# Image-prompt cross-attention followed by self-attention, cross-attention and feed-forward layers

A Trainium2 kernel in raw Bass, and a series of changes to it. Each change is traced through the code, then its result is given.

The kernel runs a first attention over text and image-prompt tokens in `QT` blocks of ten steps (two batches by five groups of four heads), then three layer norms, each in front of a further stage: a self-attention over ten head pairs, a cross-attention over ten head pairs, and a feed-forward layer. SP loads inputs and weights, Pool spreads and splits weights and copies tails, the PE multiplies and transposes into eight PSUM banks, ScalarE takes exponentials and evacuates, and VectorE takes maxima, residuals and norms. In the first attention small rings are reused, five slots of `P0` and two of `PT0`, guarded by counting semaphores such as `p0_ready`, `u0_ready` and `u0_taken`. In the later attentions banks 6 and 7 are shared by several kinds of product, and `shared` computes the `misc` and `taken` counts that hand each bank over. Beside tensors of the common `stack` such as `X`, SBUF tensors come from separate stacks, `first` for the first attention and `attn` for the self-attention, with the use `out_3` marking the passage from one to the other.

## The inputs

The reference program's inputs, by name, type and shape:

~~~text
x: float32 [2, 512, 160]
ctx_2048: float32 [2, 154, 256]
fside_S_0: float32 [512]
L0_xattn_W_q: float32 [160, 160]
L0_xattn_W_k: float32 [256, 160]
L0_xattn_W_v: float32 [256, 160]
L0_xattn_W_k_ip: float32 [256, 160]
L0_xattn_W_v_ip: float32 [256, 160]
L0_xattn_W_out: float32 [160, 160]
L0_xattn_b_out: float32 [160]
L1_xattn_a1_wq: float32 [160, 1280]
L1_xattn_a1_wk: float32 [160, 1280]
L1_xattn_a1_wv: float32 [160, 1280]
L1_xattn_a1_wo: float32 [1280, 160]
L1_xattn_a1_bo: float32 [160]
L1_xattn_a2_wq: float32 [160, 1280]
L1_xattn_a2_wk: float32 [256, 1280]
L1_xattn_a2_wv: float32 [256, 1280]
L1_xattn_a2_wo: float32 [1280, 160]
L1_xattn_a2_bo: float32 [160]
L1_xattn_ff_w1: float32 [160, 1280]
L1_xattn_ff_b1: float32 [1280]
L1_xattn_ff_w2: float32 [640, 160]
L1_xattn_ff_b2: float32 [160]
L1_xattn_ln1_g: float32 [160]
L1_xattn_ln1_b: float32 [160]
L1_xattn_ln2_g: float32 [160]
L1_xattn_ln2_b: float32 [160]
L1_xattn_ln3_g: float32 [160]
L1_xattn_ln3_b: float32 [160]
~~~

## The kernel

This version passes the check below. Parts that the changes do not touch are left out, as marked.

~~~python
import concourse.bass as bass
from concourse import mybir
from contextlib import ExitStack
B, S, C = 2, 512, 160
T, E = 154, 256
NIP = 4
TT = T - NIP
HEADS = 20
P = 128
QT = S // P
NT = B * QT
N = B * S
CT = C - P
KC = S // P
EC = E // P
D0 = C // HEADS
D1 = 64
PAIRS = HEADS // 2
G4 = HEADS // 4
FF = 4 * C
FCH = FF // P
TXTAIL = TT - P
TTAIL = T - P
PW = 160
RHS = TT + D0 + NIP
RHT = TXTAIL + D0 + NIP
ST = 2 + D0 + NIP + NIP
STEPS0 = B * G4
EPS_NORM = 1e-12
EPS_LN = 1e-5
TINY = 1e-30
SEM_SCALE = 0.5
def cross_attention_block_kernel(nc, A, out):
    F32, F32R = mybir.dt.float32, mybir.dt.float32r
    ALU = mybir.AluOpType
    ACT = mybir.ActivationFunctionType
    AX = mybir.AxisListType
    x, ctx_in = A["x"], A["ctx_2048"]
    with ExitStack() as stack:
        def sb(name, shape, dt=F32):
            return stack.enter_context(nc.sbuf_tensor(name, shape, dt))
        def sem(name):
            return stack.enter_context(nc.semaphore(name))
        bank01 = stack.enter_context(nc.psum_tensor("bank01", [P, 2, 512], F32))
        bank23 = stack.enter_context(nc.psum_tensor("bank23", [P, 2, 512], F32))
        bank45 = stack.enter_context(nc.psum_tensor("bank45", [P, 2, 512], F32))
        bank67 = stack.enter_context(nc.psum_tensor("bank67", [P, 2, 512], F32))
        bank = [t[:, k, :] for t in (bank01, bank23, bank45, bank67) for k in range(2)]
        ident = sb("ident", [P, P])
        X = sb("X", [P, NT, C])
# ... lines 51 to 61 left out
        def sb0(name, shape, dt=F32):
            return first.enter_context(nc.sbuf_tensor(name, shape, dt))
# ... lines 64 to 91 left out
        FT = sb0("FT", [4 * HEADS, N])
        TX = sb0("TX", [P, NT, HEADS, D0])
# ... lines 94 to 118 left out
        def sba(name, shape, dt=F32R):
            return attn.enter_context(nc.sbuf_tensor(name, shape, dt))
# ... lines 121 to 148 left out
        USES = [("cT0", "act"), ("cT1", "act"), ("ipT", "dve"),
# ... lines 150 to 160 left out
        def make(pe, name):
            k = index[name]
            if k >= 8:
                taken(pe, USES[k - 8][0])
            return bank[k % 8]
        def taken(eng, name):
            eng.wait_ge(by_act if USES[index[name]][1] == "act" else by_dve, count[name])
        def made(eng, name):
            eng.wait_ge(ps_ready, index[name] + 1)
            return bank[index[name] % 8]
# ... lines 171 to 182 left out
        def reach(eng, sem_, n):
            if isinstance(n, int) and n <= 0:
                return
            eng.wait_ge(sem_, n)
        def sweep(eng, total, body):
            body(0)
            with eng.Fori(1, total - 1) as i:
                body(i)
            body(total - 1)
        def inside(i, k, per, total):
            return not isinstance(i, int) or 0 <= i * per + k < total
        UNITS = B * PAIRS
        MISC = [[("k", 1, 6), ("q", 1, 7), ("v", 1, 6), ("sums", -1, 7), ("outa", -1, 6), ("outb", -1, 7)],
                [("v", 1, 6), ("outa", -1, 7), ("outb", -1, 6), ("k", 2, 7), ("q", 2, 6), ("sums", 0, 7)]]
        def shared(a, i, v, kind):
            b6 = {n: bk for n, _, bk in MISC[a]}[kind]
            def exact(u):
                n = 0
                for w_ in range(-2, u + 1):
                    for name, rel, bk in MISC[a]:
                        if 0 <= w_ + rel < UNITS and bk == b6:
                            n += 1
                        if w_ == u and name == kind:
                            break
                return n
            if isinstance(i, int):
                return b6, exact(B * i + v)
            return b6, i * 6 + (exact(B * 2 + v) - 12)
        def use(pe, a, i, v, kind):
            bk, n = shared(a, i, v, kind)
            reach(pe, at[a][f"taken{bk}"], n - 1)
            return bank[bk]
        def finish(a, kind, ins):
            ins.then_inc(at[a][f"misc{ {n: bk for n, _, bk in MISC[a]}[kind] }"], 1)
        def arrived(eng, a, i, v, kind):
            bk, n = shared(a, i, v, kind)
            reach(eng, at[a][f"misc{bk}"], n)
            return bank[bk]
        def take(a, kind, ins):
            ins.then_inc(at[a][f"taken{ {n: bk for n, _, bk in MISC[a]}[kind] }"], 1)
        def gone(eng, a, i, v, kind):
            bk, n = shared(a, i, v, kind)
            reach(eng, at[a][f"taken{bk}"], n)
        W_IN = [("L0_xattn_W_k", 0), ("L0_xattn_W_k_ip", 1), ("L0_xattn_W_v", 2), ("L0_xattn_W_v_ip", 3)]
        SMALL = 3 * 2 * 4 + 4 + 2
        @block.sync
        def _(sp):
            for b in range(B):
                sp.dma_start(cm[:, b, :], ctx_in[b, 0:P, :]).then_inc(loaded_ctx, 16)
                sp.dma_start(ct[:, b, :], ctx_in[b, P:T, :]).then_inc(loaded_ctx, 16)
                sp.dma_start(ipn[b * NIP:(b + 1) * NIP, :], ctx_in[b, TT:T, :]).then_inc(loaded_ctx, 16)
            sp.dma_start(X[:, :, :], x.rearrange("b (t p) c -> p (b t) c", p=P)).then_inc(loaded_x, 16)
            for name, k in W_IN:
# ... lines 236 to 240 left out
            for k in range(3):
                for j, v in enumerate(("g", "b")):
                    col = A[f"L1_xattn_ln{k + 1}_{v}"].rearrange("(c a) -> c a", a=1)
                    sp.dma_start(gcol[:, 4 * k + j:4 * k + j + 1], col[0:P, :]).then_inc(loaded_small, 16)
                    for rep in range(3):
                        sp.dma_start(gcol[rep * CT:(rep + 1) * CT, 4 * k + 2 + j:4 * k + 3 + j], col[P:C, :])\
                            .then_inc(loaded_small, 16)
            for k, v in enumerate(("L0_xattn_b_out", "L1_xattn_a1_bo", "L1_xattn_a2_bo", "L1_xattn_ff_b2")):
                sp.dma_start(brow[:, k, :], A[v].rearrange("(a c) -> a c", a=1).broadcast_to([P, C]))\
                    .then_inc(loaded_small, 16)
            sp.dma_start(b1col[:, :], A["L1_xattn_ff_b1"].rearrange("(c p) -> p c", p=P),
                         allow_slow_non_contiguous=True).then_inc(loaded_small, 16)
            sp.dma_start(smask[:, :], A["fside_S_0"].rearrange("(t p) -> p t", p=P),
                         allow_slow_non_contiguous=True).then_inc(loaded_small, 16)
            taken(sp, "out_3")
            def load_pair(i, a):
                q, pre = at[a], ("a1", "a2")[a]
                if a == 0:
                    reach(sp, q["w"], i * 12)
                else:
                    reach(sp, q["wv"], i * 2)
                for n in ("q", "k", "v"):
                    src = A[f"L1_xattn_{pre}_w{n}"]
                    sp.dma_start(raw[n][:, :], src[0:P, bass.ds(i * P, P)]).then_inc(q["raw"], 16)
                    if src.shape[0] == E:
                        sp.dma_start(rawt[n][:, :], src[P:E, bass.ds(i * P, P)]).then_inc(q["raw"], 16)
                    else:
                        for k in range(3):
                            sp.dma_start(rawt[n][k * CT:(k + 1) * CT, :], src[P:C, bass.ds(i * P, P)])\
                                .then_inc(q["raw"], 16)
                reach(sp, q["wo"], i)
                sp.dma_start(raw["o"][:, :], A[f"L1_xattn_{pre}_wo"][bass.ds(i * P, P), :])\
                    .then_inc(q["rawo"], 16)
            sweep(sp, PAIRS, lambda i: load_pair(i, 0))
            sp.wait_ge(at[0]["w"], 12 * PAIRS)
            sp.wait_ge(at[0]["wo"], PAIRS)
            load_pair(0, 1)
            sp.wait_ge(xn_ready, 2)
            ff1 = A["L1_xattn_ff_w1"]
            sp.dma_start(f1raw[:, :], ff1[0:P, :]).then_inc(ff_raw, 16)
            for k in range(3):
                sp.dma_start(f1rawt[k * CT:(k + 1) * CT, :], ff1[P:C, :]).then_inc(ff_raw, 16)
            sp.dma_start(f2w[:, :, :], A["L1_xattn_ff_w2"].rearrange("(c p) n -> p c n", p=P)).then_inc(ff_raw, 16)
            with sp.Fori(1, PAIRS) as i:
                load_pair(i, 1)
            rows = out.rearrange("b (t p) c -> p (b t) c", p=P)
            for k, t in enumerate(range(0, NT, 3)):
                n = min(3, NT - t)
                sp.wait_ge(x_final, k + 1)
                sp.dma_start(rows[:, t:t + n, :], X[:, t:t + n, :]).then_inc(stored, 16)
            sp.wait_ge(stored, 16 * 3)
        @block.gpsimd
        def _(pool):
            steps = 0
            def hold(sem_, value):
                if isinstance(value, int) and value <= 0:
                    return
                pool.wait_ge(sem_, value)
                pool.sem_inc(pool_held, 1)
            def link(ins):
                nonlocal steps
                steps += 1
                ins.then_inc(pool_step, 1)
                pool.wait_ge(pool_step, steps)
# ... lines 305 to 307 left out
            pool.memset(GVt[:, :, :, :, :], 0.0).then_inc(pool_step, 1)
            pool.memset(P0[:, :, :, TT:PW], 0.0).then_inc(pool_step, 1)
            pool.memset(cT4[:, :, :, :, :], 0.0).then_inc(pool_step, 1)
            pool.memset(wqe[:, :, :], 0.0).then_inc(pool_step, 1)
# ... lines 312 to 320 left out
            pool.affine_select(out=bm, in_=bm, compare_op=ALU.is_ge, fill=0.0, base=NIP - 1,
                               pattern=[[NIP, HEADS], [0, D0]], channel_multiplier=-1).then_inc(masks_ready, 1)
            pool.wait_ge(loaded_w0, 16 * 8)
            for dst, src in [(wqe[:, :, 0:24], wq0[:, :]), (wqet[:, :, 0:24], wq0t[:, :])] + [
                    (wke[:, k, c, :, 0:24], wkv0[:, k, c, :]) for k in range(2) for c in range(EC)]:
                rows = src.shape[0]
                pool.tensor_copy(dst.rearrange("p h (r d) -> p h r d", r=3),
                                 src.rearrange("p (h r d) -> p h r d", r=1, d=D0)
                                 .broadcast_to([rows, HEADS, 3, D0])).then_inc(spread_ready, 1)
            taken(pool, "cT1")
            for c in range(EC):
                pool.tensor_copy(ipR[:, c, :, :, :], cT[:, c, :, TT:T].rearrange("p b (h n) -> p b h n", h=1)
                                 .broadcast_to([P, B, HEADS, NIP])).then_inc(ip_ready, 1)
            for c in range(EC):
                for b in range(B):
                    pool.tensor_copy(cT4[:, c, b, :, 0:TTAIL],
                                     cT[:, c, b, P:T].rearrange("p (j n) -> p j n", j=1)
                                     .broadcast_to([P, 4, TTAIL])).then_inc(ip_ready, 1)
            def queries0(i, n):
                if inside(i, 0, 1, QT):
                    if not isinstance(i, int) or i > 0:
                        hold(s0_ready, (i - 1) * STEPS0 + n + 1)
                    b, g = n // G4, n % G4
                    pool.tensor_copy(qs0[:, b, g, :], QT0[:, g, bass.ds(i * P + b * S, P)]).then_inc(q0_ready, 1)
            def tails0(i, k):
                if inside(i, k, STEPS0, QT * STEPS0):
                    hold(p0_ready, i * STEPS0 + k + 1)
                    hold(t0_ready, i * STEPS0 + k - 1)
                    pool.tensor_copy(P0t[:, k % 2, :, :], P0[:, k % STEPS0 % 5, :, P:PW]).then_inc(p0t_ready, 1)
            def save0(i, b):
                if inside(i, 0, 1, QT):
                    hold(u0_taken, i * 2 * STEPS0 + 2 * (b + 1) * G4)
                    t = bass.ds(i + b * QT, 1)
                    pool.tensor_copy(sta[:, t, :, 0:1], st0[:, b:b + 1, :, 0:1]).then_inc(st0_saved, 1)
                    pool.tensor_copy(sta[:, t, :, 1:2], den0[:, b:b + 1, :].rearrange("p b (h o) -> p b h o", o=1))\
                        .then_inc(st0_saved, 1)
                    pool.tensor_copy(sta[:, t, :, 2:ST], st0[:, b:b + 1, :, 2:ST]).then_inc(st0_saved, 1)
            def first_block(i):
                for k in range(STEPS0):
                    tails0(i, k + 2)
                    if k == 0:
                        save0(i - 1, 1)
                    if k == 5:
                        save0(i, 0)
                    queries0(i + 1, k)
            taken(pool, f"Q0_{G4 - 1}_{B - 1}")
            for n in range(STEPS0):
                queries0(0, n)
            tails0(0, 0)
            tails0(0, 1)
            sweep(pool, QT, first_block)
            save0(QT - 1, 1)
            pool.wait_ge(loaded_small, 16 * SMALL)
            taken(pool, "x_t1")
            pool.tensor_tensor(X[:, :, :], X[:, :, :], brow[:, 0:1, :].broadcast_to([P, NT, C]), ALU.add)\
                .then_inc(bias_added, 1)
            taken(pool, "out_3")
            for t in (kL[:, :, :, :].bitcast(F32), vH[:, :, :, :, :].bitcast(F32), vL[:, :, :, :, :].bitcast(F32),
                      k2H[:, :, :, :].bitcast(F32), k2L[:, :, :, :].bitcast(F32), vZ2[:, :, :, :],
                      vZ2t[:, :, :, :], P2[:, :, :, T:PW]):
                pool.memset(t, 0.0).then_inc(zeroed, 1)
            def after_norm(k):
                pool.wait_ge(xn_ready, k + 1)
                pool.tensor_copy(XN3[:, :, :, :], XN[:, :, P:C].rearrange("p t (o c) -> p t o c", o=1)
                                 .broadcast_to([P, NT, 3, CT])).then_inc(xn3_ready, 1)
                pool.tensor_tensor(X[:, :, :], X[:, :, :], brow[:, k + 1:k + 2, :].broadcast_to([P, NT, C]),
                                   ALU.add).then_inc(bias_added, 1)
            def split_weights(names, q, before):
                for n in names:
                    pool.tensor_copy(wh[n][:, :], raw[n][:, :]).then_inc(q["w"], 1)
                    pool.tensor_copy(w3[n][:, :], rawt[n][0:3 * CT, :]).then_inc(q["w"], 1)
                hold(q["w"], before + 2 * len(names))
                for n in names:
                    pool.tensor_tensor(wl[n][:, :], raw[n][:, :], wh[n][:, :].bitcast(F32), ALU.subtract)\
                        .then_inc(q["w"], 1)
                    r = slice(0, CT)
                    pool.tensor_tensor(w3[n][r, :], rawt[n][r, :], w3[n][r, :].bitcast(F32), ALU.subtract)\
                        .then_inc(q["w"], 1)
# ... lines 399 to 409 left out
            after_norm(0)
            def weights1(i):
                if inside(i, 0, 1, PAIRS):
                    hold(q["raw"], i * 192 + 192)
                    if not isinstance(i, int) or i > 0:
                        bk, n = shared(0, i - 1, 0, "v")
                        hold(q[f"misc{bk}"], n)
                    split_weights(("q", "k", "v"), q, i * 12)
            def copy_keys(i, v):
                if not inside(i, v, B, UNITS):
                    return
                hold(q["rsp"], i * B + v - 1)
                hold(q["w"], 12 if v == 0 else 0)
                i, b = (i + 1, 0) if v == 2 else (i, v)
                hold(q["kh"], i * B + b + 1)
                pool.tensor_copy(kS[64:P, b, 0, :], kS[0:64, b, 0, :]).then_inc(q["kc"], 1)
                hold(q["kc"], i * 4 + 2 * b + 1)
                pool.tensor_copy(kS[0:64, b, 1, :], kS[64:P, b, 1, :]).then_inc(q["kc"], 1)
                hold(q["kc"], i * 4 + 2 * b + 2)
            def self_attention(i):
                copy_keys(i, 1)
                weights1(i + 1)
                spread(0, i, 0)
                copy_keys(i, 2)
                spread(0, i, 1)
# ... lines 435 to 449 left out
            def value_weights2(i):
                if inside(i, 0, 1, PAIRS):
                    hold(r["raw"], i * 128 + 128)
                    if not isinstance(i, int) or i > 0:
                        bk, n = shared(1, i - 1, 0, "v")
                        hold(r[f"misc{bk}"], n)
                    for c, src in enumerate((raw, rawt)):
                        pool.tensor_copy(cwv[:, c, :], src["v"][:, :]).then_inc(r["wv"], 1)
            def tails2(i, k):
                if inside(i, k, 4, 4 * PAIRS):
                    hold(r["p"], i * 8 + 2 * k + 2)
                    hold(r["t"], i * 4 + k - 1)
                    pool.tensor_copy(P2t[:, k % 2, :, :], P2[:, k % 2, :, P:PW]).then_inc(r["pt"], 1)
# ... lines 463 to 498 left out
        def _(act):
            def copy(out_, in_, **kw):
                return act.activation(out_, in_, ACT.Copy, **kw)
            act.wait_ge(square_ready, 1)
# ... lines 503 to 506 left out
            for h in range(B):
                copy(nTm[:, h * S:(h + 1) * S], made(act, f"x_m{h}")).then_inc(by_act, 1)
            for n, (name, _) in enumerate([u for u in USES if u[0][:3] in ("K0_", "Q0_")]):
                if n >= 2:
                    taken(act, [u[0] for u in USES if u[0][:3] in ("K0_", "Q0_")][n - 2])
                cols = B * T if name[0] == "K" else 512
                copy(hi0[:, n % 2, 0:cols], made(act, name)[:, 0:cols],
                     scale=1.0 if name[0] == "K" else D0 ** -0.5).then_inc(hi_ready, 1)
            for b in range(B):
                ps = made(act, f"GV_{b}")
                copy(GV[:, b, :, 0:P], ps[:, 0:P].rearrange("p (h t) -> p h t", h=1).broadcast_to([P, HEADS, P]))
                copy(GV[:, b, :, P:TT], ps[:, P:TT].rearrange("p (h t) -> p h t", h=1)
                     .broadcast_to([P, HEADS, TXTAIL]), scale=2.0)
                copy(GV[:, b, :, TT:TT + D0], ps[:, TT:TT + C].rearrange("p (h d) -> p h d", d=D0))
                copy(GV[:, b, :, TT + D0:RHS], ps[:, TT + C:TT + C + NIP].rearrange("p (h n) -> p h n", h=1)
                     .broadcast_to([P, HEADS, NIP])).then_inc(by_act, 1)
            def exps0(i, k):
                if not inside(i, k, STEPS0, QT * STEPS0):
                    return
                v, g = k // G4, k % G4
                reach(act, m0_ready, i * STEPS0 + k + 1)
                reach(act, u0_taken, i * 2 * STEPS0 + 2 * k - 8)
                if g == 0:
                    reach(act, st0_saved, i * 6 + 3 * v - 3)
                for j in range(4):
                    ins = act.activation(P0[:, k % 5, j, 0:TT],
                                         (bank01, bank23)[k % 2][:, j // 2, j % 2 * T:j % 2 * T + TT],
                                         ACT.Exp, bias=nmax0[:, k % 5, j:j + 1],
                                         accum_out=den0[:, v % B, 4 * g + j:4 * g + j + 1])
                ins.then_inc(p0_ready, 1)
            def evac0(i, k):
                if not inside(i, k, STEPS0, QT * STEPS0):
                    return
                reach(act, t0_ready, i * STEPS0 + k + 1)
                reach(act, u0_ready, i * 2 * STEPS0 + 2 * k - 2)
                copy(PT0[:, k % 2, :, :], bank45[:, 0, :].rearrange("p (j s) -> p j s", j=4))
                copy(PT0t[:, k % 2, :], bank45[:, 1, 0:P]).then_inc(pt0_ready, 1)
            def first_block(i):
                for k in range(STEPS0):
                    exps0(i, k + 2)
                    evac0(i, k + 1)
            exps0(0, 0)
            exps0(0, 1)
            evac0(0, 0)
            sweep(act, QT, first_block)
            act.wait_ge(square_ready, 2)
            act.activation(h1[:, :, :], h3[:, :, :], ACT.Sqrt).then_inc(root_ready, 1)
            act.wait_ge(f_ready, 1)
            act.activation(f2[:, :, :, :], f1[:, :, :, :], ACT.Exp).then_inc(fe_ready, 1)
            for h in range(B):
                copy(FT[:, h * S:(h + 1) * S], made(act, f"F_{h}")[0:4 * HEADS, :]).then_inc(by_act, 1)
            for h in range(B):
                copy(OTm[:, h * S:(h + 1) * S], made(act, f"O_m{h}")).then_inc(by_act, 1)
            for h in range(B):
                copy(OTt[:, h * S:(h + 1) * S], made(act, f"O_t{h}")[0:CT, :]).then_inc(by_act, 1)
            def norm_out(n):
                act.wait_ge(square_ready, n + 2)
# ... lines 564 to 575 left out
            def out_weights(a, i, v):
                q = at[a]
                reach(act, q["rawo"], i * 16 + 16)
                if not isinstance(i, int) or i > 0:
                    arrived(act, a, i, v, "outb")
                copy(wo[:, :], raw["o"][:, :]).then_inc(q["wo"], 1)
            def spread_sums(a, i, v):
                unit = i * B + v + (0 if a == 1 else -1)
                ps = arrived(act, a, i, v, "sums")
                reach(act, at[a]["o"], unit)
                take(a, "sums", copy(rbs[:, :], ps))
            norm_out(1)
            q = at[0]
            def high1(i, v, kind):
                if not inside(i, v + 1, B, UNITS):
                    return
                b = (v + 1) % B
                ps = arrived(act, 0, i, v, kind)
                if kind == "k":
                    copy(kS[0:64, b, 0, :], ps[0:64, :])
                    copy(kS[64:P, b, 1, :], ps[64:P, :]).then_inc(q["kh"], 1)
                elif kind == "q":
                    copy(qS[0:64, b, 0, :], ps[0:64, :], scale=D1 ** -0.5)
                    copy(qS[64:P, b, 1, :], ps[64:P, :], scale=D1 ** -0.5).then_inc(q["qh"], 1)
                else:
                    reach(act, q["pv"], i * 16 + 8 * v)
                    ps = ps.rearrange("p (k d) -> p k d", k=KC)
                    copy(vH[:, b, 0, :, 0:64], ps[:, :, 0:64])
                    copy(vH[:, b, 1, :, 64:P], ps[:, :, 64:P]).then_inc(q["vh"], 1)
            def exp1(i, k):
                if not inside(i, k, 16, 16 * PAIRS):
                    return
                reach(act, q["m"], i * 16 + k + 1)
# ... lines 609 to 615 left out
            def high_p(i, k):
                reach(act, q["t"], i * 16 + k + 1)
                reach(act, q["pv"], i * 16 + k - 3)
                copy(pH[:, k % 4, :], bank[2 + k % 2]).then_inc(q["ph"], 1)
            def self_attention(i):
                for k in range(16):
# ... lines 622 to 655 left out
            def high2(i, v, kind):
                if not inside(i, v + 2, B, UNITS):
                    return
                b = v % B
                ps = arrived(act, 1, i, v, kind)
                if kind == "k":
                    copy(k2H[0:64, b, 0, :], ps[0:64, 0:T])
                    copy(k2H[64:P, b, 1, :], ps[64:P, 0:T]).then_inc(r["kh"], 1)
                else:
                    copy(q2H[:, b, :], ps, scale=D1 ** -0.5).then_inc(r["qh"], 1)
            def cross_attention(i):
                for k in range(4):
                    exps2(i, k + 2)
                    if k % 2:
                        high2(i, k // 2, "k")
                        high2(i, k // 2, "q")
                        if k == 1:
                            out_weights(1, i, 0)
                        spread_sums(1, i, k // 2)
# ... lines 675 to 689 left out
        def _(dve):
            steps = 0
            def link(ins):
                nonlocal steps
                steps += 1
                ins.then_inc(dve_step, 1)
                dve.wait_ge(dve_step, steps)
# ... lines 697 to 712 left out
            for h in range(B):
                dve.tensor_copy(nTt[0:CT, h * S:(h + 1) * S], made(dve, f"x_t{h}")[0:CT, :]).then_inc(by_dve, 1)
            for n, (name, _) in enumerate([u for u in USES if u[0][:3] in ("K0_", "Q0_")]):
                ps = made(dve, name)
# ... lines 717 to 747 left out
            for b in range(B):
                dve.tensor_tensor(VB0[:, b, :], made(dve, f"VB_{b}")[0:4 * HEADS, 0:C], bmask[:, :], ALU.mult)\
                    .then_inc(by_dve, 1)
            def max0(i, k):
                if not inside(i, k, STEPS0, QT * STEPS0):
                    return
                v, g = k // G4, k % G4
                sc = (bank01, bank23)[k % 2][:, :, 0:2 * T].rearrange("p k (j t) -> p k j t", j=2)
                reach(dve, s0_ready, i * STEPS0 + k + 1)
                if g == 0:
                    reach(dve, st0_saved, i * 6 + 3 * v - 3)
                dve.tensor_reduce(nmax0[:, k % 5, :].rearrange("p (k j) -> p k j", k=2), sc[:, :, :, 0:TT], AX.X,
                                  ALU.max, negate=True)
                dve.tensor_copy(st0[:, v % B, 4 * g:4 * g + 4, 2 + D0 + NIP:ST].rearrange("p (k j) n -> p k j n", k=2),
                                sc[:, :, :, TT:T]).then_inc(m0_ready, 1)
            def norms0(i, k):
                b, g = k // G4, k % G4
                for j in range(4):
                    if j % 2 == 0:
                        reach(dve, u0_ready, i * 2 * STEPS0 + 2 * k + j // 2 + 1)
                    u = bank67[:, j // 2, j % 2 * RHS:j % 2 * RHS + RHS]
                    dve.tensor_tensor_reduce(out=P0[:, k % 5, j, 0:TT], in0=u[:, 0:TT], in1=P0[:, k % 5, j, 0:TT],
                                             scale=1.0, scalar=0.0, op0=ALU.mult, op1=ALU.add,
                                             accum_out=st0[:, b, 4 * g + j, 0:1])
                    if j % 2:
                        h = 4 * g + j - 1
                        dve.tensor_copy(st0[:, b, h:h + 2, 2:2 + D0 + NIP],
                                        bank67[:, j // 2, 0:2 * RHS].rearrange("p (j t) -> p j t", j=2)[:, :, TT:RHS])\
                            .then_inc(u0_taken, 1)
            def first_block(i):
                for k in range(STEPS0):
                    max0(i, k + 3)
                    norms0(i, k)
            max0(0, 0)
            max0(0, 1)
            max0(0, 2)
            sweep(dve, QT, first_block)
            reach(dve, st0_saved, 6 * QT)
            sq, sums = sta[:, :, :, 0], sta[:, :, :, 1]
            text, dots, simg = sta[:, :, :, 2:2 + D0], sta[:, :, :, 2 + D0:2 + D0 + NIP], sta[:, :, :, 2 + D0 + NIP:ST]
            def wide(t, n):
                return t[:, :, :].rearrange("p t (h o) -> p t h o", o=1).broadcast_to([P, NT, HEADS, n])
# ... lines 790 to 793 left out
            link(dve.reciprocal(h1[:, :, :], h2[:, :, :]))
            link(dve.tensor_tensor(f1[:, :, :, :], dots, wide(h1, NIP), ALU.mult))
            link(dve.scalar_tensor_tensor(out=f2[:, :, :, :], in0=f1[:, :, :, :], scalar=SEM_SCALE, in1=simg,
                                          op0=ALU.mult, op1=ALU.add))
            link(dve.tensor_reduce(h2[:, :, :], f2[:, :, :, :], AX.X, ALU.max))
            dve.tensor_tensor(f1[:, :, :, :], f2[:, :, :, :], wide(h2, NIP), ALU.subtract).then_inc(f_ready, 1)
            link(dve.reciprocal(h3[:, :, :], sums))
            dve.tensor_tensor(TX[:, :, :, :], text, wide(h3, D0), ALU.mult).then_inc(dve_step, 1)
            steps += 1
            dve.wait_ge(fe_ready, 1)
# ... lines 804 to 810 left out
            link(ins)
            dve.tensor_tensor(f1[:, :, :, :], f2[:, :, :, :], wide(h3, NIP), ALU.mult).then_inc(fn_ready, 1)
            dve.wait_ge(bias_added, 1)
            for k in range(4):
# ... lines 815 to 819 left out
            def norm():
                nonlocal steps, norms
                for t in range(NT):
                    dve.bn_stats(bn6[:, t, :], X[:, t, :]).then_inc(dve_step, 1)
                for t in range(NT):
                    dve.wait_ge(dve_step, steps + t + 1)
                    dve.bn_aggr(mv[:, t, :], bn6[:, t, :]).then_inc(dve_step, 1)
                steps += 2 * NT
                dve.wait_ge(dve_step, steps)
                dve.tensor_scalar(var[:, :], mv[:, :, 1], EPS_LN, None, ALU.add).then_inc(square_ready, 1)
                norms += 1
                dve.wait_ge(root_ready, 2 + norms)
                link(dve.reciprocal(rstd[:, :], root[:, :]))
                for t in range(NT):
                    ins = dve.tensor_scalar(XN[:, t, :], X[:, t, :], mv[:, t, 0:1], rstd[:, t:t + 1],
                                            ALU.subtract, ALU.mult)
                ins.then_inc(xn_ready, 1)
                low = slice(2 * CT, 3 * CT)
                for b in range(B):
                    cols = slice(b * S, (b + 1) * S)
                    taken(dve, f"n{norms}_m{b}")
                    dve.tensor_tensor(nTl[:, cols], nTm[:, cols], nTh[:, cols].bitcast(F32), ALU.subtract)\
                        .then_inc(nl_ready, 1)
                    taken(dve, f"n{norms}_t{b}")
                    dve.tensor_tensor(nT3[low, cols], nTt[low, cols], nT3[low, cols].bitcast(F32), ALU.subtract)\
                        .then_inc(nl_ready, 1)
            def add_out(a, i, v, half):
                kind = ("outa", "outb")[half]
                if not inside(i, v - 1, B, UNITS):
                    return
                t = (v - 1) % B * QT + 2 * half
                take(a, kind, dve.tensor_tensor(X[:, t:t + 2, :], X[:, t:t + 2, :],
                                                arrived(dve, a, i, v, kind)[:, 0:2 * C]
                                                .rearrange("p (t c) -> p t c", t=2), ALU.add))
            def inverse_sums(a, i, v):
                q = at[a]
                per = 16 if a == 0 else 8
                reach(dve, q["p"], i * per + per // 2 * (v + 1))
                reach(dve, q["rsp"], i * B + v - 1)
                dve.reciprocal(rden[:, v, :, :], den[:, v, :, :]).then_inc(q["rden"], 1)
            norm()
            dve.wait_ge(bias_added, 2)
            dve.wait_ge(zeroed, 8)
            q = at[0]
            def low1(i, v, kind):
                if not inside(i, v + 1, B, UNITS):
                    return
                b = (v + 1) % B
                ps = arrived(dve, 0, i, v, kind)
                reach(dve, q[kind + "h"], i * B + v + 2)
                if kind == "k":
                    dve.tensor_tensor(kL[0:64, b, 0, :], ps[0:64, :], kS[0:64, b, 0, :].bitcast(F32), ALU.subtract)
                    ins = dve.tensor_tensor(kL[64:P, b, 1, :], ps[64:P, :], kS[64:P, b, 1, :].bitcast(F32),
                                            ALU.subtract)
                elif kind == "q":
                    dve.scalar_tensor_tensor(out=qS[64:P, b, 0, :], in0=ps[0:64, :], scalar=D1 ** -0.5,
                                             in1=qS[0:64, b, 0, :].bitcast(F32), op0=ALU.mult, op1=ALU.subtract)
                    ins = dve.scalar_tensor_tensor(out=qS[0:64, b, 1, :], in0=ps[64:P, :], scalar=D1 ** -0.5,
                                                   in1=qS[64:P, b, 1, :].bitcast(F32), op0=ALU.mult,
                                                   op1=ALU.subtract)
                else:
                    ps = ps.rearrange("p (k d) -> p k d", k=KC)
                    for h in range(2):
                        c = slice(64 * h, 64 * h + 64)
                        ins = dve.tensor_tensor(vL[:, b, h, :, c], ps[:, :, c], vH[:, b, h, :, c].bitcast(F32),
                                                ALU.subtract)
                take(0, kind, ins)
            def max1(i, k):
                if not inside(i, k, 16, 16 * PAIRS):
                    return
                reach(dve, q["s"], i * 16 + k + 1)
                dve.tensor_reduce(nmax[:, k // 4 % 2, k % 4:k % 4 + 1], bank[k % 2], AX.X, ALU.max, negate=True)\
                    .then_inc(q["m"], 1)
            def low_p(i, k):
                reach(dve, q["ph"], i * 16 + k + 1)
                dve.tensor_tensor(pL[:, k % 4, :], bank[2 + k % 2], pH[:, k % 4, :].bitcast(F32), ALU.subtract)\
                    .then_inc(q["pd"], 1)
            def scale_out1(i, v):
                if not inside(i, v - 1, B, UNITS):
                    return
                gone(dve, 0, i, v, "sums")
                reach(dve, q["pv"], i * 16 + 8 * v)
                b = (v - 1) % B
                dve.tensor_tensor(oT[:, b, :], bank[4 + b], rbs[:, :], ALU.mult).then_inc(q["o"], 1)
# ... lines 904 to 930 left out
            def max2(i, k):
                if not inside(i, k, 4, 4 * PAIRS):
                    return
                for j in range(2):
                    reach(dve, r["s"], i * 8 + 2 * k + j + 1)
                    dve.tensor_reduce(nmax2[:, k % 2, 2 * j:2 * j + 2],
                                      bank[j][:, 0:2 * T].rearrange("p (h t) -> p h t", h=2),
                                      AX.X, ALU.max, negate=True).then_inc(r["m"], 1)
            def evac2(i, k):
                if not inside(i, k, 4, 4 * PAIRS):
                    return
                reach(dve, r["t"], i * 4 + k + 1)
                reach(dve, r["pv"], i * 4 + k - 1)
                dve.tensor_copy(P2T[:, k % 2, :, :], bank[2 + k % 2].rearrange("p (j s) -> p j s", j=4))
                dve.tensor_copy(P2Tt[:, k % 2, :], bank[4][:, 0:P]).then_inc(r["pd"], 1)
# ... lines 946 to 974 left out
            def scale_out2(i, v):
                gone(dve, 1, i, v, "sums")
                reach(dve, r["pv"], i * 4 + 2 * v + 2)
                dve.tensor_tensor(oT[:, v, :], bank[5], rbs[:, :], ALU.mult).then_inc(r["o"], 1)
# ... lines 979 to 1022 left out
        def _(pe):
            def done(ins):
                ins.then_inc(ps_ready, 1)
# ... lines 1026 to 1039 left out
            def turn(src, kind):
                for part, cols in (("m", slice(0, P)), ("t", slice(P, C))):
                    for h in range(B):
                        ps = make(pe, f"{kind}_{part}{h}")
                        for t in range(QT):
                            ins = pe.transpose(ps[0:cols.stop - cols.start, t * P:(t + 1) * P],
                                               src[:, h * QT + t, cols], ident[:, :])
                        done(ins)
# ... lines 1048 to 1079 left out
            for b in range(B):
# ... lines 1081 to 1084 left out
                done(ins)
            taken(pe, "GVt_1")
            taken(pe, "VB_1")
            taken(pe, "GV_1")
            def scores0(i, k):
                if not inside(i, k, STEPS0, QT * STEPS0):
                    return
                v, g = k // G4, k % G4
                reach(pe, q0_ready, i * STEPS0 + k + 1)
                reach(pe, p0_ready, i * STEPS0 + k - 1)
                sc = (bank01, bank23)[k % 2]
                for j in range(2):
                    ins = pe.matmul(sc[:, j, 0:2 * T], qs0[:, v % B, g, :], KB0[:, g, v % B, 2 * j:2 * j + 2, :],
                                    start=True, stop=True)
                ins.then_inc(s0_ready, 1)
            def turn0(i, k):
                if not inside(i, k, STEPS0, QT * STEPS0):
                    return
                reach(pe, p0_ready, i * STEPS0 + k + 1)
                reach(pe, pt0_ready, i * STEPS0 + k)
                for j in range(4):
                    pe.transpose(bank45[:, 0, j * P:(j + 1) * P], P0[:, k % STEPS0 % 5, j, 0:P], ident[:, :])
                reach(pe, p0t_ready, i * STEPS0 + k + 1)
                pe.transpose(bank45[:, 1, 0:P], P0t[:, k % 2, :, :], ident[:, :]).then_inc(t0_ready, 1)
            def mix0(i, n):
                b, g = n // G4, n % G4
                reach(pe, pt0_ready, i * STEPS0 + n + 1)
                for k in range(2):
                    reach(pe, u0_taken, i * 2 * STEPS0 + 2 * n + k - 1)
                    for j in range(2):
                        pe.matmul(bank67[:, k, j * RHS:(j + 1) * RHS], PT0[:, n % 2, 2 * k + j, :],
                                  GV[:, b, 4 * g + 2 * k + j, :], start=(j == 0), stop=False, skip_group_check=True)
                    ins = pe.matmul(bank67[:, k, 0:2 * RHS].rearrange("p (j t) -> p j t", j=2)[:, :, P:RHS],
                                    PT0t[:, n % 2, :], GVt[:, b, g, 2 * k:2 * k + 2, :], start=False, stop=True,
                                    skip_group_check=True)
                    ins.then_inc(u0_ready, 1)
            def first_block(i):
                for k in range(STEPS0):
                    scores0(i, k + 3)
                    turn0(i, k + 1)
                    mix0(i, k)
            scores0(0, 0)
            scores0(0, 1)
            scores0(0, 2)
            turn0(0, 0)
            sweep(pe, QT, first_block)
            pe.wait_ge(fn_ready, 1)
            for h in range(B):
                ps = make(pe, f"F_{h}")
                for t in range(QT):
# ... lines 1135 to 1137 left out
            for part, lo, hi in (("m", 0, P), ("t", P, C)):
                for b in range(B):
                    ps = make(pe, f"O_{part}{b}")[0:hi - lo, :]
                    taken(pe, f"F_{b}")
                    pe.matmul(ps, VB0[:, b, lo:hi], FT[:, b * S:(b + 1) * S], start=True, stop=False,
                              skip_group_check=True)
# ... lines 1144 to 1157 left out
            def turn_norm(n):
                pe.wait_ge(xn_ready, n)
                for b in range(B):
                    for part in ("m", "t"):
# ... lines 1162 to 1172 left out
            def by_weights(ps, high, low, third, cols):
                pe.matmul(ps, high, nTh[:, cols], start=True, stop=False)
                pe.matmul(ps, low, nTh[:, cols], start=False, stop=False)
                pe.matmul(ps, high, nTl[:, cols], start=False, stop=False)
                return pe.matmul(ps, third, nT3[:, cols], start=False, stop=True)
            def spread_sums(a, i, v):
                ps = use(pe, a, i, v, "sums")
                reach(pe, at[a]["rsp"], i * B + v + (0 if a == 0 else 1))
                for t in range(QT):
                    ins = pe.transpose(ps[:, t * P:(t + 1) * P], rsp[:, t, :, :], ident[:, :])
                finish(a, "sums", ins)
# ... lines 1184 to 1230 left out
            def turn1(i, k):
                if k % 4 == 0:
                    reach(pe, q["p"], i * 16 + k + 4)
                reach(pe, q["pd"], i * 16 + k - 1)
                for t in range(QT):
                    ins = pe.transpose(bank[2 + k % 2][:, t * P:(t + 1) * P],
                                       pr[:, k // 4 % 2, t, k % 4 * P:(k % 4 + 1) * P], ident[:, :])
                ins.then_inc(q["t"], 1)
# ... lines 1239 to 1372 left out
            def ff_in(c, s, made_sem, free):
                for h in range(B):
                    reach(pe, free, (c - 1) * B + h + 1)
                    w_ = slice(s * FF + c * P, s * FF + (c + 1) * P)
                    by_weights(bank[2 * s + h], f1h[:, w_], f1l[:, w_], f13[:, w_], slice(h * S, (h + 1) * S))\
                        .then_inc(made_sem, 1)
# ... lines 1379 to 1395 left out
def kernel(**inputs):
# ... lines 1397 to 1402 left out
    for name in inputs:
        a = _np.ascontiguousarray(inputs[name])
        arrays[f"in_{name}"] = a
        aps[name] = nc.dram_tensor(f"in_{name}", a.shape, _mybir.dt.from_np(a.dtype), kind="ExternalInput").ap()
    result = nc.dram_tensor("result", (B, S, C), _mybir.dt.float32, kind="ExternalOutput").ap()
# ... lines 1408 to 1411 left out
~~~

## The check

Each version is built for the chip and then run in the instruction-level simulator with its race detector on. The run must end, and the outputs must be finite and agree with the reference within bounds. A version can fail by a data race (a PSUM bank conflict among them), a semaphore race, a deadlock, NaN or inf, wrong values, a read of memory that it has not written, or a refusal by the build. The simulator fills memory that was never written with NaN and refuses most reads of bytes that still belong to an earlier tile.

## Change 1, to the kernel above

~~~diff
--- before.py
+++ after.py
@@ -592,13 +592,16 @@
                 b = (v + 1) % B
                 ps = arrived(act, 0, i, v, kind)
                 if kind == "k":
-                    copy(kS[0:64, b, 0, :], ps[0:64, :])
-                    copy(kS[64:P, b, 1, :], ps[64:P, :]).then_inc(q["kh"], 1)
+                    for rows in (slice(0, 64), slice(64, P)):
+                        copy(kS[rows, b, 0, :], ps[0:64, :])
+                        ins = copy(kS[rows, b, 1, :], ps[64:P, :])
+                    ins.then_inc(q["kh"], 1)
                 elif kind == "q":
                     copy(qS[0:64, b, 0, :], ps[0:64, :], scale=D1 ** -0.5)
                     copy(qS[64:P, b, 1, :], ps[64:P, :], scale=D1 ** -0.5).then_inc(q["qh"], 1)
                 else:
                     reach(act, q["pv"], i * 16 + 8 * v)
+                    act.wait_ge(zeroed, 3)
                     ps = ps.rearrange("p (k d) -> p k d", k=KC)
                     copy(vH[:, b, 0, :, 0:64], ps[:, :, 0:64])
                     copy(vH[:, b, 1, :, 64:P], ps[:, :, 64:P]).then_inc(q["vh"], 1)
@@ -831,9 +834,10 @@
                 dve.wait_ge(root_ready, 2 + norms)
                 link(dve.reciprocal(rstd[:, :], root[:, :]))
                 for t in range(NT):
-                    ins = dve.tensor_scalar(XN[:, t, :], X[:, t, :], mv[:, t, 0:1], rstd[:, t:t + 1],
+                    ins = dve.tensor_scalar(XN[:, t, 0:C], X[:, t, :], mv[:, t, 0:1], rstd[:, t:t + 1],
                                             ALU.subtract, ALU.mult)
-                ins.then_inc(xn_ready, 1)
+                    if t % QT == QT - 1:
+                        ins.then_inc(xn_ready, 1)
                 low = slice(2 * CT, 3 * CT)
                 for b in range(B):
                     cols = slice(b * S, (b + 1) * S)
~~~

The change makes `high1` write both row halves of `kS` from PSUM, adds a `zeroed` wait before its `vH` copies, and has `norm` increment `xn_ready` once per `QT` tiles. Two things are to be checked: whether the ScalarE writes of `kS` are ordered against those of `copy_keys`, and whether each wait on `xn_ready` still implies that every tile of `XN` it covers is written.

`high1` now issues four ScalarE copies into `kS` and increments `kh` on the last. ScalarE's queue is strict FIFO, and `copy_keys` holds `q["kh"]` at `i * B + b + 1` before its copies, so Pool follows all four. The next rewrite already had to follow Pool's copies, whose sources are `kS[0:64, b, 0, :]` and `kS[64:P, b, 1, :]`. `zeroed` receives eight increments, the one for `vH` second, from memsets that Pool issues before `after_norm(0)`, so the wait for 3 is met.

`norm` loops over `NT` = 8 tiles with `QT` = 4, so `xn_ready` rises after tile index 3 and again after index 7, twice per norm. The waits still count norms. `after_norm(0)` waits for `k + 1` = 1, which the first half alone supplies.

Pool then copies `XN[:, :, P:C]`, all eight tiles, into `XN3`, while VectorE may still be writing the last four. That read is ordered only after the first half, which is a data race. `after_norm(1)` waits for 2, a value the first norm already gives; that second fault lies later in Pool's queue.

Verdict: it fails with a data race.

Result: the version failed with a data race.

~~~text
RaceCondition: Single-core race (core 0)
READ(XN) without proper synchronization with prior op WRITE(XN) which is DVE instruction #617, but this READ is only synchronized with DVE instructions through #614.
Prior Instruction I-2835 : DVE TensorScalarPtr out=[dt.float32@XN_set+960:[[1280, 128], [1, 160]]] in=[dt.float32@X_set+960:[[1280, 128], [1, 160]], dt.float32@mv_set+12:[[16, 128], [1, 1]], dt.float32@rstd_set+6:[[8, 128], [1, 1]]] op0=AluOpType.subtract reverse0=False op1=AluOpType.mult reverse1=False apply_transpose=False is_tensor_scalar_addr=False is_scalar_tensor_tensor=False is_tensor_tensor_scan=False negate_second_output=False 
Current Instruction I-658 :  PL TensorCopy wait:S[xn_ready]>=1 out=[dt.float32@XN3_set:[[768, 128], [1, 768]]] in=[dt.float32@XN_set+128:[[1280, 128], [160, 8], [0, 3], [1, 32]]]  update:S[xn3_ready]++1
~~~

## Change 2, to the kernel above

~~~diff
--- before.py
+++ after.py
@@ -336,12 +336,11 @@
                     pool.tensor_copy(cT4[:, c, b, :, 0:TTAIL],
                                      cT[:, c, b, P:T].rearrange("p (j n) -> p j n", j=1)
                                      .broadcast_to([P, 4, TTAIL])).then_inc(ip_ready, 1)
-            def queries0(i, n):
+            def queries0(i, b):
                 if inside(i, 0, 1, QT):
                     if not isinstance(i, int) or i > 0:
-                        hold(s0_ready, (i - 1) * STEPS0 + n + 1)
-                    b, g = n // G4, n % G4
-                    pool.tensor_copy(qs0[:, b, g, :], QT0[:, g, bass.ds(i * P + b * S, P)]).then_inc(q0_ready, 1)
+                        hold(s0_ready, (i - 1) * STEPS0 + (b + 1) * G4)
+                    pool.tensor_copy(qs0[:, b, :, :], QT0[:, :, bass.ds(i * P + b * S, P)]).then_inc(q0_ready, 1)
             def tails0(i, k):
                 if inside(i, k, STEPS0, QT * STEPS0):
                     hold(p0_ready, i * STEPS0 + k + 1)
@@ -349,7 +348,7 @@
                     pool.tensor_copy(P0t[:, k % 2, :, :], P0[:, k % STEPS0 % 5, :, P:PW]).then_inc(p0t_ready, 1)
             def save0(i, b):
                 if inside(i, 0, 1, QT):
-                    hold(u0_taken, i * 2 * STEPS0 + 2 * (b + 1) * G4)
+                    hold(u0_taken, i * STEPS0 + (b + 1) * G4)
                     t = bass.ds(i + b * QT, 1)
                     pool.tensor_copy(sta[:, t, :, 0:1], st0[:, b:b + 1, :, 0:1]).then_inc(st0_saved, 1)
                     pool.tensor_copy(sta[:, t, :, 1:2], den0[:, b:b + 1, :].rearrange("p b (h o) -> p b h o", o=1))\
@@ -360,12 +359,15 @@
                     tails0(i, k + 2)
                     if k == 0:
                         save0(i - 1, 1)
+                    if k == 3:
+                        queries0(i + 1, 0)
                     if k == 5:
                         save0(i, 0)
-                    queries0(i + 1, k)
+                    if k == 8:
+                        queries0(i + 1, 1)
             taken(pool, f"Q0_{G4 - 1}_{B - 1}")
-            for n in range(STEPS0):
-                queries0(0, n)
+            queries0(0, 0)
+            queries0(0, 1)
             tails0(0, 0)
             tails0(0, 1)
             sweep(pool, QT, first_block)
@@ -525,7 +527,7 @@
                     return
                 v, g = k // G4, k % G4
                 reach(act, m0_ready, i * STEPS0 + k + 1)
-                reach(act, u0_taken, i * 2 * STEPS0 + 2 * k - 8)
+                reach(act, u0_taken, i * STEPS0 + k - 4)
                 if g == 0:
                     reach(act, st0_saved, i * 6 + 3 * v - 3)
                 for j in range(4):
@@ -538,13 +540,13 @@
                 if not inside(i, k, STEPS0, QT * STEPS0):
                     return
                 reach(act, t0_ready, i * STEPS0 + k + 1)
-                reach(act, u0_ready, i * 2 * STEPS0 + 2 * k - 2)
+                reach(act, u0_ready, i * STEPS0 + k - 1)
                 copy(PT0[:, k % 2, :, :], bank45[:, 0, :].rearrange("p (j s) -> p j s", j=4))
                 copy(PT0t[:, k % 2, :], bank45[:, 1, 0:P]).then_inc(pt0_ready, 1)
             def first_block(i):
                 for k in range(STEPS0):
+                    evac0(i, k + 1)
                     exps0(i, k + 2)
-                    evac0(i, k + 1)
             exps0(0, 0)
             exps0(0, 1)
             evac0(0, 0)
@@ -762,25 +764,21 @@
                                 sc[:, :, :, TT:T]).then_inc(m0_ready, 1)
             def norms0(i, k):
                 b, g = k // G4, k % G4
+                reach(dve, u0_ready, i * STEPS0 + k + 1)
                 for j in range(4):
-                    if j % 2 == 0:
-                        reach(dve, u0_ready, i * 2 * STEPS0 + 2 * k + j // 2 + 1)
                     u = bank67[:, j // 2, j % 2 * RHS:j % 2 * RHS + RHS]
                     dve.tensor_tensor_reduce(out=P0[:, k % 5, j, 0:TT], in0=u[:, 0:TT], in1=P0[:, k % 5, j, 0:TT],
                                              scale=1.0, scalar=0.0, op0=ALU.mult, op1=ALU.add,
                                              accum_out=st0[:, b, 4 * g + j, 0:1])
-                    if j % 2:
-                        h = 4 * g + j - 1
-                        dve.tensor_copy(st0[:, b, h:h + 2, 2:2 + D0 + NIP],
-                                        bank67[:, j // 2, 0:2 * RHS].rearrange("p (j t) -> p j t", j=2)[:, :, TT:RHS])\
-                            .then_inc(u0_taken, 1)
+                dve.tensor_copy(st0[:, b, 4 * g:4 * g + 4, 2:2 + D0 + NIP].rearrange("p (k j) n -> p k j n", k=2),
+                                bank67[:, :, 0:2 * RHS].rearrange("p k (j t) -> p k j t", j=2)[:, :, :, TT:RHS])\
+                    .then_inc(u0_taken, 1)
             def first_block(i):
                 for k in range(STEPS0):
-                    max0(i, k + 3)
+                    max0(i, k + 2)
                     norms0(i, k)
             max0(0, 0)
             max0(0, 1)
-            max0(0, 2)
             sweep(dve, QT, first_block)
             reach(dve, st0_saved, 6 * QT)
             sq, sums = sta[:, :, :, 0], sta[:, :, :, 1]
@@ -1090,7 +1088,8 @@
                 if not inside(i, k, STEPS0, QT * STEPS0):
                     return
                 v, g = k // G4, k % G4
-                reach(pe, q0_ready, i * STEPS0 + k + 1)
+                if g == 0:
+                    reach(pe, q0_ready, i * B + v + 1)
                 reach(pe, p0_ready, i * STEPS0 + k - 1)
                 sc = (bank01, bank23)[k % 2]
                 for j in range(2):
@@ -1109,23 +1108,22 @@
             def mix0(i, n):
                 b, g = n // G4, n % G4
                 reach(pe, pt0_ready, i * STEPS0 + n + 1)
+                reach(pe, u0_taken, i * STEPS0 + n)
                 for k in range(2):
-                    reach(pe, u0_taken, i * 2 * STEPS0 + 2 * n + k - 1)
                     for j in range(2):
                         pe.matmul(bank67[:, k, j * RHS:(j + 1) * RHS], PT0[:, n % 2, 2 * k + j, :],
                                   GV[:, b, 4 * g + 2 * k + j, :], start=(j == 0), stop=False, skip_group_check=True)
                     ins = pe.matmul(bank67[:, k, 0:2 * RHS].rearrange("p (j t) -> p j t", j=2)[:, :, P:RHS],
                                     PT0t[:, n % 2, :], GVt[:, b, g, 2 * k:2 * k + 2, :], start=False, stop=True,
                                     skip_group_check=True)
-                    ins.then_inc(u0_ready, 1)
+                ins.then_inc(u0_ready, 1)
             def first_block(i):
                 for k in range(STEPS0):
-                    scores0(i, k + 3)
+                    scores0(i, k + 2)
                     turn0(i, k + 1)
                     mix0(i, k)
             scores0(0, 0)
             scores0(0, 1)
-            scores0(0, 2)
             turn0(0, 0)
             sweep(pe, QT, first_block)
             pe.wait_ge(fn_ready, 1)
~~~

The change copies `qs0` once per batch, counts `u0_ready` and `u0_taken` once per step, shortens the score lookahead to two, and runs `evac0` before `exps0`. Two things are to be checked: whether the `s0_ready` and `q0_ready` thresholds order each `qs0` rewrite against `scores0` without a cycle of waits, and whether every `u0_ready` and `u0_taken` threshold protects `P0`, `PT0`, `st0` and `bank67`.

`queries0(i, b)` rewrites `qs0[:, b, :, :]` once `s0_ready` reaches `(i - 1) * STEPS0 + (b + 1) * G4`, so the five steps that read that half in the previous block are scored. It adds one to `q0_ready`, two per block, and `i * B + v + 1` names exactly batch `v` of block `i`. Pool refills at `k == 3` and `k == 8`, after `tails0(i, 5)` and `tails0(i, 10)`, whose `p0_ready` counts 10i+6 and 10i+11 already imply those scores. Step 10 needs only batch 0, and batch 1 is first needed five steps later, so no circle forms.

`mix0` adds one to `u0_ready` after both banks, `norms0` one to `u0_taken` after its last read. `mix0` at step n waits for n, so `bank67` is free. `exps0` waits for `k - 4`, so step k-5 has left its `P0` slot; `evac0` waits for `k - 1`, so step k-2 has left `PT0`. `save0` waits for all five steps of its batch, and `max0` still waits for `st0_saved`. `evac0(i, k + 1)` needs nothing that ScalarE queues later than the exponentials of one iteration earlier.

Verdict: it passes the check.

Result: the version passed the check.

## Change 3, to the kernel above

~~~diff
--- before.py
+++ after.py
@@ -859,7 +859,6 @@
                 dve.reciprocal(rden[:, v, :, :], den[:, v, :, :]).then_inc(q["rden"], 1)
             norm()
             dve.wait_ge(bias_added, 2)
-            dve.wait_ge(zeroed, 8)
             q = at[0]
             def low1(i, v, kind):
                 if not inside(i, v + 1, B, UNITS):
@@ -868,6 +867,7 @@
                 ps = arrived(dve, 0, i, v, kind)
                 reach(dve, q[kind + "h"], i * B + v + 2)
                 if kind == "k":
+                    dve.wait_ge(zeroed, 1)
                     dve.tensor_tensor(kL[0:64, b, 0, :], ps[0:64, :], kS[0:64, b, 0, :].bitcast(F32), ALU.subtract)
                     ins = dve.tensor_tensor(kL[64:P, b, 1, :], ps[64:P, :], kS[64:P, b, 1, :].bitcast(F32),
                                             ALU.subtract)
~~~

The change removes VectorE's wait for all eight `zeroed` increments after the first `norm()` and puts a wait for one increment before the `kL` writes in `low1`. Two things are to be checked: whether the writes of `vH` and `vL` are ordered after Pool's memsets by other waits, and whether later accesses to `k2H`, `k2L`, `vZ2`, `vZ2t` and `P2` are ordered after theirs.

Pool issues eight memsets, `kL` first, then `vH` and `vL`, and only afterwards `after_norm(0)`, whose add to `X` gives the second `bias_added` increment. The GPSIMD page of the Trainium skill says that an instruction completes when all eight cores are done and that each core goes on only after its own share. The add covers 128 partitions, so `dve.wait_ge(bias_added, 2)`, which stays, implies all eight memsets. VectorE's writes of `kL` and `vL` follow that wait; the new wait for 1 matches `kL` being first.

ScalarE writes `vH` after `arrived(act, 0, i, v, kind)`. `MISC[0]` puts `k` and `v` in bank 6, and `use` for the first `v` waits for `taken6` at 1, the `take` by `low1` on `k`. That instruction follows VectorE's `bias_added` wait, so the memset of `vH` comes first.

The other five buffers are zeroed before the same add. VectorE touches them after its wait, ScalarE writes `k2H` in `high2` behind those `vH` copies in its FIFO, and Pool's `tails2` reads the padding of `P2` after its `hold` on `r["p"]`, which ScalarE raises behind the same `vH` copies.

Verdict: it passes the check.

Result: the version passed the check.
